# A change to a kernel

A Trainium2 kernel in raw Bass. Each change is traced through the code before it is run; then its result is given, and at the end why.

## The inputs

From the reference program:

~~~python
kernel_name = 'mk_dlrm_tower_d1_rec_r8_4334e6'
~~~

The reference program's inputs, by name, type and shape:

~~~text
dense_ctx: float32 [512, 16]
ids: int32 [512, 27]
tbl_0: float32 [125000, 128]
tbl_1: float32 [12500, 128]
tbl_2: float32 [12500, 128]
tbl_3: float32 [1250, 128]
tbl_4: float32 [12500, 128]
tbl_5: float32 [1000, 128]
tbl_6: float32 [12500, 128]
tbl_7: float32 [1250, 128]
tbl_8: float32 [1250, 128]
tbl_9: float32 [12500, 128]
tbl_10: float32 [1000, 128]
tbl_11: float32 [12500, 128]
tbl_12: float32 [1000, 128]
tbl_13: float32 [1250, 128]
tbl_14: float32 [12500, 128]
tbl_15: float32 [1250, 128]
tbl_16: float32 [1250, 128]
tbl_17: float32 [1250, 128]
tbl_18: float32 [1250, 128]
tbl_19: float32 [12500, 128]
tbl_20: float32 [1250, 128]
tbl_21: float32 [1250, 128]
tbl_22: float32 [1250, 128]
tbl_23: float32 [1000, 128]
tbl_24: float32 [1000, 128]
tbl_25: float32 [1000, 128]
tbl_26: float32 [1250, 128]
W_top1: float32 [367, 512]
b_top1: float32 [512]
W_top2: float32 [512, 256]
b_top2: float32 [256]
W_top3: float32 [256, 1]
~~~

## The kernel

This version passes the check below.

~~~python
import concourse.bass as bass
from concourse import mybir
from contextlib import ExitStack
def dlrm_tower(nc, dense_rows, ids, picked_ids, gathered_tables, picked_tables,
               w1_chunks, b1_cols, w2, b2_cols, w3_cols, out):
    fp32 = mybir.dt.float32
    fp32r = mybir.dt.float32r
    i32 = mybir.dt.int32
    ALU = mybir.AluOpType
    ACT = mybir.ActivationFunctionType
    P = 128
    FG = len(gathered_tables)
    FP, B = picked_ids.shape
    F = FG + FP
    D = gathered_tables[0].shape[1]
    T = B // P
    S = 4
    G = P // S
    QUADS = [list(range(f, min(f + 4, FG))) for f in range(0, FG, 4)]
    NQ = len(QUADS)
    GB = 4
    GU = 2 * GB
    U = G // GU
    J = F - 1
    DN = dense_rows.shape[0]
    NB = F // WIDTH
    NC = len(CHUNKS)
    PAIR_ROWS = [sum(WIDTH * (end - first) for b, first, end in chunk) for chunk in CHUNKS]
    ROWS = PAIR_ROWS[:NC - 1] + [PAIR_ROWS[NC - 1] + DN]
    N1 = w2.shape[0] // P
    N2 = w2.shape[1] // P
    ORDER = [0, 2, 1, 3]
    V = P
    CH = [t.shape[0] // V for t in picked_tables]
    CM = max(CH)
    WARM_UP = 10
    BY_ACT = [2] * FP
    HOT_SPLIT = 3
    PAUSE = 448
    TABLES = 3
    RING = 10
    DUE = [2, 3, 4, 5, 7, 8, 9, 10, 11]
    DURING_PICKS = len(DUE)
    ctx = ExitStack()
    with ctx:
        def sb(name, shape, dt=fp32):
            return ctx.enter_context(nc.sbuf_tensor(name, shape, dt))
        def pb(name, shape, dt=fp32):
            return ctx.enter_context(nc.psum_tensor(name, shape, dt))
        def sem(name):
            return ctx.enter_context(nc.semaphore(name))
        ids_sb = sb("ids_sb", [P, T, FG], i32)
        pick_ids = sb("pick_ids", [V, TABLES, B], i32)
        row_int = sb("row_int", [V, 2, CM], i32)
        row_no = sb("row_no", [V, 2, CM])
        table = sb("table", [V, TABLES, CM, D])
        parts = sb("parts", [V, 2, 2, CM, D], fp32r)
        hot = sb("hot", [V, 2, CM, B], fp32r)
        ident = sb("ident", [P, P])
        pause = sb("pause", [P, PAUSE])
        rows = sb("rows", [P, RING, 4, D])
        ET = sb("ET", [P, T, G, F, S])
        gram = sb("gram", [S * J, 2, S, F, G])
        zT = sb("zT", [P, T, NC, P])
        w1_sb = sb("w1_sb", [P, NC, N1 * P])
        w2_sb = sb("w2_sb", [P, N1, N2 * P])
        w3_sb = sb("w3_sb", [P, N2])
        b1_sb = sb("b1_sb", [P, N1])
        b2_sb = sb("b2_sb", [P, N2])
        h1 = sb("h1", [P, N1, P])
        h2 = sb("h2", [P, N2, P])
        y_sb = table[0:1, 0, 0:B // D, :].rearrange("o a d -> o (a d)")
        psT = pb("psT", [P, 2, 4, P])
        psG = pb("psG", [P, 2, 2, 512])
        psH = pb("psH", [P, 2, 4, P])
        def h1_psum(t, n):
            return psG[:, n // 2, n % 2, 0:P] if t == T - 1 else psH[:, n // 2, n % 2, :]
        def h2_psum(t, n):
            return psH[:, n, 2, :] if t == T - 1 else psH[:, 0, 2 + n, :]
        def y_psum(t):
            return psH[0:1, 0 if t == T - 1 else 1, 3, :]
        psP = psG[:, :, 0, :]
        psN = psH[:, 1, 0, 0:2 * CM].rearrange("p (x c) -> p x c", x=2)
        blocks = nc.dram_tensor("pair_blocks", (T, NB, S, J, WIDTH * G), fp32, kind="Internal").ap()
        ids_in = sem("ids_in")
        paused = sem("paused")
        ident_zero = sem("ident_zero")
        ident_ready = sem("ident_ready")
        w1_in = sem("w1_in")
        w2_in = sem("w2_in")
        small_in = sem("small_in")
        dense_in = sem("dense_in")
        gathered = [[sem(f"gathered_{t}_{q}") for q in range(NQ)] for t in range(T)]
        pick_ids_in = [sem(f"pick_ids_in_{k}") for k in range(FP)]
        row_int_ready = sem("row_int_ready")
        row_no_ready = sem("row_no_ready")
        table_in = [sem(f"table_in_{k}") for k in range(FP)]
        distance_ready = sem("distance_ready")
        last_hot_ready = sem("last_hot_ready")
        hot_ready = sem("hot_ready")
        high_ready = sem("high_ready")
        first_half_ready = sem("first_half_ready")
        low_ready = sem("low_ready")
        filled = sem("filled")
        picked = sem("picked")
        picked_out = sem("picked_out")
        et_dve = sem("et_dve")
        et_act = sem("et_act")
        multiplied = sem("multiplied")
        gram_dve = sem("gram_dve")
        gram_act = sem("gram_act")
        blocks_out = [sem(f"blocks_out_{t}") for t in range(T)]
        chunk_in = [[sem(f"chunk_in_{t}_{c}") for c in range(NC)] for t in range(T)]
        l1_done = sem("l1_done")
        l2_done = sem("l2_done")
        l3_done = sem("l3_done")
        h1_dve = sem("h1_dve")
        h1_act = sem("h1_act")
        h2_dve = sem("h2_dve")
        h2_act = sem("h2_act")
        y_ready = sem("y_ready")
        out_done = sem("out_done")
        def write_blocks(eng, t, s):
            src = gram[s:S * J:S, t % 2, s, :, :].rearrange("i (b j) g -> i b (j g)", b=NB)
            eng.dma_start(blocks[t, :, s, :, :].rearrange("b i x -> i b x"), src).then_inc(blocks_out[t], 16)
        def read_pairs(eng, t, c):
            r = 0
            for b, first, end in CHUNKS[c]:
                n = WIDTH * (end - first)
                src = blocks[t, b, :, first:end, :].rearrange("s i (j g) -> (i j) s g", g=G)
                eng.dma_start(zT[r:r + n, t, c, :].rearrange("r (s g) -> r s g", s=S), src).then_inc(chunk_in[t][c], 16)
                r += n
        def row_number(k, c):
            return row_no[:, int(CH[k] != min(CH)), c:c + 1]
        BY_DVE = [n >= DURING_PICKS and n % 2 == 0 for n in range(T * NQ)]
        def wait_copied(eng, n):
            if sum(BY_DVE[:n]):
                eng.wait_ge(et_dve, sum(BY_DVE[:n]))
            if n - sum(BY_DVE[:n]):
                eng.wait_ge(et_act, n - sum(BY_DVE[:n]))
        def quad_views(n):
            fs = QUADS[n % NQ]
            return (ET[:, n // NQ, :, fs[0]:fs[-1] + 1, :],
                    psT[:, n % 2, 0:len(fs), :].rearrange("d f (s g) -> d g f s", s=S))
        def unit_views(m, bank):
            t, u = divmod(m, U)
            g = GU * u + GB * bank
            return (gram[:, t % 2, :, :, g:g + GB].rearrange("p s j g -> p g j s"),
                    psG[0:S * J, m % 2, bank, 0:GB * S * F].rearrange("p (g j s) -> p g j s", j=F, s=S))
        def units(t):
            return [("unit", U * t + u) for u in range(U)]
        def quads(a, b):
            return [("quad", n) for n in range(a, b)]
        def mlp(t):
            return [("layer1", t), ("layer2", t), ("layer2_end", t)]
        steps = units(0) + quads(9, 10) + units(1) + quads(10, 12) + mlp(0) + units(2)
        steps += quads(12, 13) + [("layer3", 0)] + quads(13, 14) + mlp(1) + quads(14, 16) + [("layer3", 1)] + units(3)
        steps += mlp(2) + [("chunk", 0), ("layer3", T - 2), ("chunk", 1), ("chunk", 2),
("chunk", 3), ("relu1", T - 1), ("layer2", T - 1), ("layer3", T - 1)]
        block = ctx.enter_context(nc.Block())
        @block.sync
        def _(sp):
            sp.dma_start(ids_sb[:, :, :], ids).then_inc(ids_in, 16)
            for k in range(FP):
                if k >= TABLES:
                    sp.wait_ge(hot_ready, 2 * (k - TABLES + 1))
                    sp.wait_ge(last_hot_ready, sum(BY_ACT[:k - TABLES + 1]))
                if k >= 1:
                    sp.dma_start(pick_ids[:, k % TABLES, :], picked_ids[k].partition_broadcast(V)
                                 ).then_inc(pick_ids_in[k], 16)
                if k >= TABLES:
                    sp.wait_ge(low_ready, k - TABLES + 1)
                sp.dma_start(table[:, k % TABLES, 0:CH[k], :],
                             picked_tables[k].rearrange("(p c) d -> p c d", c=CH[k])).then_inc(table_in[k], 16)
            sp.dma_start(w1_sb[:, :, :], w1_chunks).then_inc(w1_in, 16)
            sp.dma_start(zT[PAIR_ROWS[NC - 1]:ROWS[NC - 1], :, NC - 1, :],
                         dense_rows.rearrange("k (t p) -> k t p", p=P)).then_inc(dense_in, 16)
            sp.dma_start(w2_sb[:, :, :], w2.rearrange("(k p) n -> p k n", p=P)).then_inc(w2_in, 16)
            sp.dma_start(b1_sb[:, :], b1_cols).then_inc(small_in, 16)
            sp.dma_start(b2_sb[:, :], b2_cols).then_inc(small_in, 16)
            sp.dma_start(w3_sb[:, :], w3_cols).then_inc(small_in, 16)
            for t in range(T):
                sp.wait_ge(gram_dve, U * (t + 1))
                sp.wait_ge(gram_act, U * (t + 1))
                for x in range(S if t < T - 1 else S // 2):
                    write_blocks(sp, t, x)
                sp.wait_ge(blocks_out[t], 16 * S)
                for c in range(NC) if t < T - 1 else (0, 2):
                    read_pairs(sp, t, c)
            sp.wait_ge(y_ready, T)
            sp.dma_start(out.rearrange("b o -> o b"), y_sb[:, :]).then_inc(out_done, 16)
            sp.wait_ge(out_done, 16)
        @block.gpsimd
        def _(pool):
            pool.memset(ident[:, :], 0.0).then_inc(ident_zero, 1)
            pool.wait_ge(ident_zero, 1)
            pool.affine_select(out=ident[:, :], in_=ident[:, :], compare_op=ALU.not_equal, fill=1.0, base=0,
                               pattern=[[-1, P]], channel_multiplier=1).then_inc(ident_ready, 1)
            for x, chunks in enumerate((min(CH), max(CH))):
                pool.iota(row_int[:, x, :], pattern=[[1, CM]], base=0, channel_multiplier=chunks
                          ).then_inc(row_int_ready, 1)
            pool.wait_ge(ids_in, 16)
            pauses = 0
            for n in range(T * NQ):
                t, q = divmod(n, NQ)
                if n >= RING:
                    pool.wait_ge(filled, n - RING + 1)
                for x, f in enumerate(QUADS[q]):
                    pool.indirect_dma_start(
                        out=rows[:, n % RING, x, :], out_offset=None, in_=gathered_tables[f],
                        in_offset=bass.IndirectOffsetOnAxis(ap=ids_sb[:, t, f:f + 1], axis=0),
                    ).then_inc(gathered[t][q], 16)
                    if pauses:
                        pool.wait_ge(paused, pauses)
                    pool.memset(pause[:, :], 0.0).then_inc(paused, 1)
                    pauses += 1
            pool.wait_ge(blocks_out[T - 1], 16 * S)
            read_pairs(pool, T - 1, 3)
            read_pairs(pool, T - 1, 1)
        @block.tensor
        def _(pe):
            def transposes(n):
                t, q = divmod(n, NQ)
                pe.wait_ge(gathered[t][q], 16 * len(QUADS[q]))
                if n >= 2:
                    wait_copied(pe, n - 1)
                for x, f in enumerate(QUADS[q]):
                    last = pe.transpose(psT[:, n % 2, x, :], rows[:, n % RING, x, :], ident[:, :])
                last.then_inc(filled, 1)
            def pick(k):
                if k >= 2:
                    pe.wait_ge(picked_out, k - 1)
                for x, ready in enumerate((high_ready, low_ready)):
                    if k == 0 and x == 0:
                        pe.wait_ge(first_half_ready, 1)
                    else:
                        pe.wait_ge(ready, k + 1)
                    for c in range(CH[k]):
                        if k == 0 and x == 0 and c == CH[k] // 2:
                            pe.wait_ge(high_ready, 1)
                        if x == 0:
                            own = CH[k] - BY_ACT[k]
                            if c < own:
                                pe.wait_ge(hot_ready, 2 * k + (1 if c < HOT_SPLIT else 2))
                            else:
                                pe.wait_ge(last_hot_ready, sum(BY_ACT[:k]) + c - own + 1)
                        last = pe.matmul(psP[:, k % 2, :], parts[:, k % 2, x, c, :], hot[:, k % 2, c, :],
                                         start=x == 0 and c == 0, stop=x == 1 and c == CH[k] - 1)
                last.then_inc(picked, 1)
            def product_unit(m):
                t, u = divmod(m, U)
                if u == 0:
                    wait_copied(pe, NQ * (t + 1))
                if m == 0:
                    pe.wait_ge(picked_out, FP)
                for x in range(GU):
                    if x % GB == 0 and m >= 2:
                        pe.wait_ge(gram_dve if x == 0 else gram_act, m - 1)
                    group = ET[:, t, GU * u + x, :, :].rearrange("d f s -> d (f s)")
                    o = psG[0:S * J, m % 2, x // GB, S * F * (x % GB):S * F * (x % GB + 1)]
                    last = pe.matmul(o, group[:, 0:S * J], group, start=True, stop=True)
                    if (x + 1) % GB == 0:
                        last.then_inc(multiplied, 1)
            def layer1(t):
                for c in range(NC):
                    pe.wait_ge(chunk_in[t][c], 16 * len(CHUNKS[c]))
                if t == 0:
                    pe.wait_ge(w1_in, 16)
                    pe.wait_ge(dense_in, 16)
                else:
                    pe.wait_ge(y_ready, t)
                for n in range(N1):
                    for c in range(NC):
                        last = pe.matmul(psH[:, n // 2, n % 2, :], w1_sb[0:ROWS[c], c, P * n:P * (n + 1)],
                                         zT[0:ROWS[c], t, c, :], start=c == 0, stop=c == NC - 1)
                    if n % 2 == 1:
                        last.then_inc(l1_done, 1)
            def last_layer1(c):
                if c == 0:
                    pe.wait_ge(gram_dve, U * T)
                    pe.wait_ge(gram_act, U * T)
                pe.wait_ge(chunk_in[T - 1][c], 16 * len(CHUNKS[c]))
                for n in ORDER:
                    last = pe.matmul(psG[:, n // 2, n % 2, 0:P], w1_sb[0:ROWS[c], c, P * n:P * (n + 1)],
                                     zT[0:ROWS[c], T - 1, c, :], start=c == 0, stop=c == NC - 1)
                    if c == NC - 1:
                        last.then_inc(l1_done, 1)
            def layer2(t, outputs):
                if t == 0:
                    pe.wait_ge(w2_in, 16)
                if t < T - 1:
                    pe.wait_ge(h1_dve, 2 * (t + 1))
                if t < T - 1:
                    order = [(k, n) for n in outputs for k in range(N1)]
                else:
                    order = [(k, n) for n in outputs for k in ORDER]
                first, end = order[0][0], order[-1][0]
                for k, n in order:
                    pe.wait_ge(h1_dve if k < 2 else h1_act, 2 * t + 1 + k % 2)
                    last = pe.matmul(h2_psum(t, n), w2_sb[:, k, P * n:P * (n + 1)], h1[:, k, :],
                                     start=k == first, stop=k == end)
                    if k == end:
                        last.then_inc(l2_done, 1)
            def layer3(t):
                if t == 0:
                    pe.wait_ge(small_in, 48)
                for k in range(N2):
                    if k == 1 and t == T - 1:
                        pe.wait_ge(h2_act, 1)
                    else:
                        pe.wait_ge(h2_dve, N2 * t + k + 1)
                    last = pe.matmul(y_psum(t), w3_sb[:, k:k + 1], h2[:, k, :], start=k == 0, stop=k == N2 - 1)
                last.then_inc(l3_done, 1)
            pe.wait_ge(ident_ready, 1)
            for x in range(WARM_UP):
                pe.matmul(psH[:, 0, 0, :], ident[:, :], ident[:, :], start=True, stop=True)
            for x in range(FP):
                pick(x)
                for n in range(DURING_PICKS):
                    if DUE[n] == x:
                        transposes(n)
            for step, x in steps:
                if step == "unit":
                    product_unit(x)
                elif step == "quad":
                    transposes(x)
                elif step == "layer1":
                    layer1(x)
                elif step == "layer2":
                    layer2(x, range(1 if x < T - 1 else N2))
                elif step == "layer2_end":
                    layer2(x, range(1, N2))
                elif step == "layer3":
                    layer3(x)
                elif step == "chunk":
                    last_layer1(x)
        @block.vector
        def _(dve):
            def quad_copy(n):
                if BY_DVE[n]:
                    dve.wait_ge(filled, n + 1)
                    dve.tensor_copy(*quad_views(n)).then_inc(et_dve, 1)
            def make_hot(k):
                dve.wait_ge(pick_ids_in[k], 16)
                if k >= 2:
                    dve.wait_ge(picked, k - 1)
                own = CH[k] - BY_ACT[k]
                for first, end in ((0, HOT_SPLIT), (HOT_SPLIT, own)):
                    shape = [V, end - first, B]
                    numbers = psN[:, int(CH[k] != min(CH)), first:end]
                    dve.tensor_tensor(hot[:, k % 2, first:end, :], pick_ids[:, k % TABLES, :].unsqueeze(1).to_broadcast(shape),
                                      numbers.unsqueeze(2).to_broadcast(shape), ALU.is_equal).then_inc(hot_ready, 1)
            def split_low(k):
                dve.wait_ge(high_ready, k + 1)
                dve.tensor_tensor(parts[:, k % 2, 1, 0:CH[k], :], table[:, k % TABLES, 0:CH[k], :],
                                  parts[:, k % 2, 0, 0:CH[k], :], ALU.subtract).then_inc(low_ready, 1)
            def unit_copies(m):
                if m // U >= 2:
                    dve.wait_ge(blocks_out[m // U - 2], 16 * S)
                dve.wait_ge(multiplied, 2 * m + 1)
                dve.tensor_copy(*unit_views(m, 0)).then_inc(gram_dve, 1)
            def relu1(t):
                for n in range(2):
                    dve.wait_ge(l1_done, 2 * t + 1 + (2 * n if t == T - 1 else 0))
                    dve.tensor_scalar(h1[:, n, :], h1_psum(t, n), b1_sb[:, n:n + 1], 0.0, ALU.add, ALU.max
                                      ).then_inc(h1_dve, 1)
            def relu2(t):
                if t < T - 1:
                    dve.wait_ge(l2_done, N2 * (t + 1))
                else:
                    dve.wait_ge(l2_done, N2 * t + 1)
                for n in range(N2 if t < T - 1 else 1):
                    dve.tensor_scalar(h2[:, n, :], h2_psum(t, n), b2_sb[:, n:n + 1], 0.0, ALU.add, ALU.max
                                      ).then_inc(h2_dve, 1)
            def take_y(t):
                dve.wait_ge(l3_done, t + 1)
                dve.tensor_copy(y_sb[:, P * t:P * (t + 1)], y_psum(t)).then_inc(y_ready, 1)
            dve.wait_ge(row_no_ready, 2)
            for k in range(FP):
                make_hot(k)
                split_low(k)
            dve.wait_ge(small_in, 48)
            for step, x in steps:
                if step == "unit":
                    unit_copies(x)
                elif step == "quad":
                    quad_copy(x)
                elif step in ("layer1", "relu1"):
                    relu1(x)
                elif step == "layer2_end" or step == "layer2" and x == T - 1:
                    relu2(x)
                elif step == "layer3":
                    take_y(x)
        @block.scalar
        def _(act):
            def quad_copy(n):
                if not BY_DVE[n]:
                    act.wait_ge(filled, n + 1)
                    act.copy(*quad_views(n)).then_inc(et_act, 1)
            def pick_copy(k):
                act.wait_ge(picked, k + 1)
                act.copy(ET[:, :, :, FG + k, :], psP[:, k % 2, :].rearrange("d (t s g) -> d t g s", t=T, s=S)
                         ).then_inc(picked_out, 1)
            def split_high(k):
                act.wait_ge(table_in[k], 16)
                if k >= 2:
                    act.wait_ge(picked, k - 1)
                half = CH[k] // 2
                if k == 0:
                    act.copy(parts[:, k % 2, 0, 0:half, :], table[:, k % TABLES, 0:half, :]).then_inc(first_half_ready, 1)
                    act.copy(parts[:, k % 2, 0, half:CH[k], :], table[:, k % TABLES, half:CH[k], :]).then_inc(high_ready, 1)
                else:
                    act.copy(parts[:, k % 2, 0, 0:CH[k], :], table[:, k % TABLES, 0:CH[k], :]).then_inc(high_ready, 1)
            def make_last_hot(k):
                act.wait_ge(pick_ids_in[k], 16)
                chunks = range(CH[k] - BY_ACT[k], CH[k])
                for c in chunks:
                    act.activation(hot[:, k % 2, c, :], pick_ids[:, k % TABLES, :], ACT.Abs, bias=row_number(k, c),
                                   scale=-1.0).then_inc(distance_ready, 1)
                for x, c in enumerate(chunks):
                    act.wait_ge(distance_ready, sum(BY_ACT[:k]) + x + 1)
                    act.activation(hot[:, k % 2, c, :], hot[:, k % 2, c, :], ACT.Relu, bias=1.0, scale=-1.0
                                   ).then_inc(last_hot_ready, 1)
            def unit_copies(m):
                if m // U >= 2:
                    act.wait_ge(blocks_out[m // U - 2], 16 * S)
                act.wait_ge(multiplied, 2 * m + 2)
                act.copy(*unit_views(m, 1)).then_inc(gram_act, 1)
                if m == U * T - 1:
                    act.wait_ge(gram_act, U * T)
                    act.wait_ge(gram_dve, U * T)
                    for x in range(S // 2, S):
                        write_blocks(act, T - 1, x)
            def relu1(t):
                for n in range(2, 4):
                    act.wait_ge(l1_done, 2 * t + 2 + (2 * (n - 2) if t == T - 1 else 0))
                    act.activation(h1[:, n, :], h1_psum(t, n), ACT.Relu, bias=b1_sb[:, n:n + 1]).then_inc(h1_act, 1)
            def last_relu2():
                act.wait_ge(l2_done, N2 * T)
                act.activation(h2[:, 1, :], h2_psum(T - 1, 1), ACT.Relu, bias=b2_sb[:, 1:2]).then_inc(h2_act, 1)
            act.dma_start(pick_ids[:, 0, :], picked_ids[0].partition_broadcast(V)).then_inc(pick_ids_in[0], 16)
            act.wait_ge(row_int_ready, 2)
            act.copy(row_no[:, :, :], row_int[:, :, :]).then_inc(row_no_ready, 1)
            act.copy(psN, row_int[:, :, :]).then_inc(row_no_ready, 1)
            act.wait_ge(row_no_ready, 2)
            split_high(0)
            make_last_hot(0)
            for x in range(FP):
                if x + 1 < FP:
                    split_high(x + 1)
                    make_last_hot(x + 1)
                pick_copy(x)
                for n in range(DURING_PICKS):
                    if DUE[n] == x:
                        quad_copy(n)
            act.wait_ge(small_in, 48)
            for step, x in steps:
                if step == "unit":
                    unit_copies(x)
                elif step == "quad":
                    quad_copy(x)
                elif step in ("layer1", "relu1"):
                    relu1(x)
                elif step == "layer2" and x == T - 1:
                    last_relu2()
def feature_order(sizes, picked):
    by_size = sorted(range(len(sizes)), key=lambda f: (-sizes[f], f))
    gather, pick = by_size[:-picked], by_size[-picked:]
    return gather, pick[::-1]
def chunk_rows(features, n_dense):
    n = len(features)
    def pair(i, j):
        a, b = sorted((features[i], features[j]))
        return a * n - a * (a + 1) // 2 + b - a - 1 if i < j else -1
    chunks = [[pair(i, j) for b, first, end in chunk for i in range(first, end)
               for j in range(WIDTH * b, WIDTH * (b + 1))] for chunk in CHUNKS]
    chunks[-1] += [n * (n - 1) // 2 + x for x in range(n_dense)]
    return [c + [-1] * (128 - len(c)) for c in chunks]
PICKED = 12
WIDTH = 9
CHUNKS = [[(2, 0, 14)], [(1, 0, 14)], [(0, 0, 8), (1, 14, 17)], [(2, 14, 26)]]
def kernel(**inputs):
    import numpy as np
    import concourse.bacc as bacc
    from concourse.bass_utils import run_bass_kernel_spmd
    def columns(v):
        return np.ascontiguousarray(np.asarray(v).reshape(-1, 128).T)
    ids = np.asarray(inputs["ids"])
    n_dense = inputs["dense_ctx"].shape[1]
    gather, pick = feature_order([inputs[f"tbl_{f}"].shape[0] for f in range(ids.shape[1])], PICKED)
    w1 = np.asarray(inputs["W_top1"])
    w1_chunks = np.zeros((128, len(CHUNKS), w1.shape[1]), w1.dtype)
    for c, chunk in enumerate(chunk_rows(gather + pick, n_dense)):
        for p, row in enumerate(chunk):
            if row >= 0:
                w1_chunks[p, c] = w1[row]
    arrays = {
        "in_dense": np.ascontiguousarray(np.asarray(inputs["dense_ctx"]).T),
        "in_ids": np.ascontiguousarray(ids[:, gather].reshape(-1, 128, len(gather)).transpose(1, 0, 2)),
        "in_picked_ids": np.ascontiguousarray(ids[:, pick].T),
        "in_w1": w1_chunks,
        "in_b1": columns(inputs["b_top1"]),
        "in_w2": np.ascontiguousarray(inputs["W_top2"]),
        "in_b2": columns(inputs["b_top2"]),
        "in_w3": columns(inputs["W_top3"]),
    }
    for f in gather + pick:
        table = np.asarray(inputs[f"tbl_{f}"])
        if f in pick:
            table = np.concatenate([table, np.zeros((-len(table) % 128, table.shape[1]), table.dtype)])
        arrays[f"in_tbl_{f}"] = np.ascontiguousarray(table)
    nc = bacc.Bacc("TRN2", target_bir_lowering=False, num_devices=1)
    aps = {name: nc.dram_tensor(name, a.shape, mybir.dt.from_np(a.dtype), kind="ExternalInput").ap()
           for name, a in arrays.items()}
    out = nc.dram_tensor("out_y", (ids.shape[0], 1), mybir.dt.float32, kind="ExternalOutput").ap()
    dlrm_tower(nc, aps["in_dense"], aps["in_ids"], aps["in_picked_ids"],
               [aps[f"in_tbl_{f}"] for f in gather], [aps[f"in_tbl_{f}"] for f in pick],
               aps["in_w1"], aps["in_b1"], aps["in_w2"], aps["in_b2"], aps["in_w3"], out)
    r = run_bass_kernel_spmd(nc, [arrays], core_ids=[0])
    return r.results[0]["out_y"]
~~~

## The check

Each version is built for the chip and then run in the instruction-level simulator with its race detector on. The run must end, and the outputs must be finite and agree with the reference within bounds. A version can fail by a data race, a semaphore race, a deadlock, NaN or inf, wrong values, a read of memory that it has not written, or a refusal by the build. The simulator fills memory that was never written with NaN and refuses most reads of bytes that still belong to an earlier tile.

## Change 1, to the kernel above

~~~diff
--- before.py
+++ after.py
@@ -36,10 +36,10 @@
     WARM_UP = 10
     BY_ACT = [2] * FP
     HOT_SPLIT = 3
-    PAUSE = 448
+    PAUSE = 320
     TABLES = 3
     RING = 10
-    DUE = [2, 3, 4, 5, 7, 8, 9, 10, 11]
+    DUE = [2, 3, 5, 5, 7, 8, 10, 10, 11]
     DURING_PICKS = len(DUE)
     ctx = ExitStack()
     with ctx:
@@ -60,7 +60,7 @@
         pause = sb("pause", [P, PAUSE])
         rows = sb("rows", [P, RING, 4, D])
         ET = sb("ET", [P, T, G, F, S])
-        gram = sb("gram", [S * J, 2, S, F, G])
+        gram = sb("gram", [P, 2, S, F, G])
         zT = sb("zT", [P, T, NC, P])
         w1_sb = sb("w1_sb", [P, NC, N1 * P])
         w2_sb = sb("w2_sb", [P, N1, N2 * P])
@@ -81,9 +81,11 @@
             return psH[0:1, 0 if t == T - 1 else 1, 3, :]
         psP = psG[:, :, 0, :]
         psN = psH[:, 1, 0, 0:2 * CM].rearrange("p (x c) -> p x c", x=2)
-        blocks = nc.dram_tensor("pair_blocks", (T, NB, S, J, WIDTH * G), fp32, kind="Internal").ap()
+        blocks = nc.dram_tensor("pair_blocks", (T, NB, S, P // S, WIDTH * G), fp32, kind="Internal").ap()
         ids_in = sem("ids_in")
         paused = sem("paused")
+        gram0_zero = sem("gram0_zero")
+        gram1_zero = sem("gram1_zero")
         ident_zero = sem("ident_zero")
         ident_ready = sem("ident_ready")
         w1_in = sem("w1_in")
@@ -121,7 +123,7 @@
         y_ready = sem("y_ready")
         out_done = sem("out_done")
         def write_blocks(eng, t, s):
-            src = gram[s:S * J:S, t % 2, s, :, :].rearrange("i (b j) g -> i b (j g)", b=NB)
+            src = gram[s:P:S, t % 2, s, :, :].rearrange("i (b j) g -> i b (j g)", b=NB)
             eng.dma_start(blocks[t, :, s, :, :].rearrange("b i x -> i b x"), src).then_inc(blocks_out[t], 16)
         def read_pairs(eng, t, c):
             r = 0
@@ -145,7 +147,7 @@
         def unit_views(m, bank):
             t, u = divmod(m, U)
             g = GU * u + GB * bank
-            return (gram[:, t % 2, :, :, g:g + GB].rearrange("p s j g -> p g j s"),
+            return (gram[0:S * J, t % 2, :, :, g:g + GB].rearrange("p s j g -> p g j s"),
                     psG[0:S * J, m % 2, bank, 0:GB * S * F].rearrange("p (g j s) -> p g j s", j=F, s=S))
         def units(t):
             return [("unit", U * t + u) for u in range(U)]
@@ -153,7 +155,7 @@
             return [("quad", n) for n in range(a, b)]
         def mlp(t):
             return [("layer1", t), ("layer2", t), ("layer2_end", t)]
-        steps = units(0) + quads(9, 10) + units(1) + quads(10, 12) + mlp(0) + units(2)
+        steps = units(0) + quads(9, 10) + units(1) + quads(10, 11) + mlp(0) + quads(11, 12) + units(2)
         steps += quads(12, 13) + [("layer3", 0)] + quads(13, 14) + mlp(1) + quads(14, 16) + [("layer3", 1)] + units(3)
         steps += mlp(2) + [("chunk", 0), ("layer3", T - 2), ("chunk", 1), ("chunk", 2),
 ("chunk", 3), ("relu1", T - 1), ("layer2", T - 1), ("layer3", T - 1)]
@@ -182,7 +184,7 @@
             for t in range(T):
                 sp.wait_ge(gram_dve, U * (t + 1))
                 sp.wait_ge(gram_act, U * (t + 1))
-                for x in range(S if t < T - 1 else S // 2):
+                for x in range(S):
                     write_blocks(sp, t, x)
                 sp.wait_ge(blocks_out[t], 16 * S)
                 for c in range(NC) if t < T - 1 else (0, 2):
@@ -199,6 +201,9 @@
             for x, chunks in enumerate((min(CH), max(CH))):
                 pool.iota(row_int[:, x, :], pattern=[[1, CM]], base=0, channel_multiplier=chunks
                           ).then_inc(row_int_ready, 1)
+            pool.wait_ge(row_int_ready, 2)
+            pool.memset(gram[96:P, 1, :, :, :], 0.0).then_inc(gram1_zero, 1)
+            pool.wait_ge(gram1_zero, 1)
             pool.wait_ge(ids_in, 16)
             pauses = 0
             for n in range(T * NQ):
@@ -375,11 +380,14 @@
             def take_y(t):
                 dve.wait_ge(l3_done, t + 1)
                 dve.tensor_copy(y_sb[:, P * t:P * (t + 1)], y_psum(t)).then_inc(y_ready, 1)
+            dve.memset(gram[96:P, 0, :, :, :], 0.0).then_inc(gram0_zero, 1)
             dve.wait_ge(row_no_ready, 2)
             for k in range(FP):
                 make_hot(k)
                 split_low(k)
             dve.wait_ge(small_in, 48)
+            dve.wait_ge(gram0_zero, 1)
+            dve.wait_ge(gram1_zero, 1)
             for step, x in steps:
                 if step == "unit":
                     unit_copies(x)
@@ -426,11 +434,6 @@
                     act.wait_ge(blocks_out[m // U - 2], 16 * S)
                 act.wait_ge(multiplied, 2 * m + 2)
                 act.copy(*unit_views(m, 1)).then_inc(gram_act, 1)
-                if m == U * T - 1:
-                    act.wait_ge(gram_act, U * T)
-                    act.wait_ge(gram_dve, U * T)
-                    for x in range(S // 2, S):
-                        write_blocks(act, T - 1, x)
             def relu1(t):
                 for n in range(2, 4):
                     act.wait_ge(l1_done, 2 * t + 2 + (2 * (n - 2) if t == T - 1 else 0))
@@ -454,6 +457,8 @@
                     if DUE[n] == x:
                         quad_copy(n)
             act.wait_ge(small_in, 48)
+            act.wait_ge(gram0_zero, 1)
+            act.wait_ge(gram1_zero, 1)
             for step, x in steps:
                 if step == "unit":
                     unit_copies(x)
~~~

### Trace

**Step 1. The hunks in order.**
- `PAUSE` 448 to 320: the width of the `pause` memset.
- `DUE` becomes `[2, 3, 5, 5, 7, 8, 10, 10, 11]`: the picks after which quads 0..8 are transposed and copied (`psT`, `filled`, `et_act`).
- `gram` grows from S*J to 128 partitions.
- `blocks` grows from J to P // S rows per (t, b, s).
- New semaphores `gram0_zero` and `gram1_zero`.
- `write_blocks` takes `gram[s:P:S, ...]`.
- `unit_views` slices `gram[0:S * J, ...]`.
- `steps`: quad 11 moves from before `mlp(0)` to after it.
- SP issues all S block writes for every t; ACT's last two are removed along with their waits.
- Pool zeroes `gram[96:P, 1]`, DVE zeroes `gram[96:P, 0]`; DVE and ACT wait on both.

**Step 2. Sizes.** The chunks use b = 0, 1, 2 with WIDTH 9, and end reaches 26, so F = 27 and J = 26. FP = 12, FG = 15, NQ = 4. S*J = 104, G = 32, U = 4. The loops below use T = 4, which fits the literal quads 9..15 and units 0..3 in `steps`. `gram` costs 2*4*27*32*4 = 27648 bytes per partition both before and after, while `pause` shrinks by 512 bytes, so SBUF demand falls.

**Step 3. Block writes.** For s = 0, `gram[0:128:4]` takes partitions 0, 4, ..., 124; for s = 3 it takes 3, ..., 127. Each is 32 rows, so the source is 32 x 3 x 288. The destination `blocks[t, :, s, :, :]` is 3 x 32 x 288, rearranged to 32 x 3 x 288. Shapes agree, and the partition step sits in dim 0, as the Trainium skill's DMA page requires. Product row f*4+s still means i = f, since the stationary operand is the first 104 columns of `(f s)`.

**Step 4. Does the read side still find its rows?** `read_pairs` takes `blocks[t, b, :, first:end, :]` with end at most 26. Within it i steps 288 and j steps 32, so `(i j)` merges because 9*32 = 288. Only the s stride changes, from 26*288 to 32*288, and the tensor shape carries it. Rows 26..31 are written and never read. The weight rows do not depend on them.

**Step 5. Are partitions 104..127 written before the DMA reads them?** The memsets cover 96..127 over all s, j, g of slots 0 and 1. Unit copies cover 0..103 for every s and j, with g = 8u..8u+3 by DVE and 8u+4..8u+7 by ACT, hence all 32 g after four units. Every byte of `gram[s:P:S, t % 2, s]` has a writer. For t = 2 and 3 the padding rows remain zero, since nothing else touches them.

**Step 6. Order of memset against unit copy, which overlap on 96..103.** DVE's memset increments `gram0_zero`; Pool's increments `gram1_zero`. Before `for step, x in steps`, both DVE and ACT execute `wait_ge(gram0_zero, 1)` and `wait_ge(gram1_zero, 1)`. DVE even waits on its own memset; the Vector page says the per-op DRAIN is not a data-visibility fence. SP's read at t = 0 needs `gram_dve` 4 and `gram_act` 4, both incremented after those waits, so it inherits the ordering. Each new semaphore has one increment of 1, so no wait is ambiguous.

**Step 7. Legality of the memsets.** Start partition 96, 32 partitions, fp32, SBUF, on Pool and DVE. Pool touches no PSUM. Neither has an input, so the quadrant-mismatch hang does not arise. Pool's added waits are met by its own iotas and its own memset; no other engine is involved, and gathers start a little later.

**Step 8. Slot reuse.** Unit 8 (t = 2) writes slot 0 after `blocks_out[0]` reaches 64: four SP DMAs of 16. Unit 12 waits for `blocks_out[1]` at 64, also four. At t = 3 the SP loop is now `range(S)`, giving 64, and the ACT loop is gone, so the count is neither short nor doubled. SP and Pool both wait for 64 before `read_pairs`. Before those writes SP holds `gram_dve` 16 and `gram_act` 16.

**Step 9. What rested on ACT's removed waits?** After unit 15 ACT goes to `relu1(2)`, which waits for `l1_done` 6 from PE; `layer1(2)` follows `layer2(1)` on PE, whose matmuls complete in order, so old `h1[:, 2:4]` readers are finished. `psG` reuse is guarded by PE itself: `last_layer1(0)` waits for `gram_dve` and `gram_act` at U*T. `last_relu2` writes `h2[:, 1]` after `l2_done` 8, which follows `layer3(2)` on PE. Nothing leaned on the removed pair.

**Step 10. The new DUE.** Could two quads at one pick block each other?
- x = 2: quad 0. x = 3: quad 1.
- x = 5: PE runs pick 5, then quads 2 and 3. Quad 2 needs `et_act` 1, quad 3 needs 2; ACT supplied both at x = 2 and 3. ACT at x = 5 copies 2 then 3 after `pick_copy(5)`.
- x = 10: quad 6 needs copies 0..4, quad 7 needs 0..5, all done by x = 8.
- x = 11: quad 8 needs copies 0..6, made by ACT at x = 10.

PE's pick 6 needs `high_ready` 7, which ACT issues at x = 5 before those quad copies. Pick 11 likewise has `split_high(11)` ahead of quads 6 and 7 on ACT. The list is nondecreasing, so both engines keep order 0..8. Gathers 0..9 need no `filled`. No cycle.

**Step 11. Quad 11 after mlp(0).** BY_DVE holds for 10, 12, 14. PE order: quad 10, mlp(0), quad 11, units 8..11. Quad 11 needs copies 0..9: `et_act` 10, given by ACT's quad 9 before mlp(0). It writes psT bank 1, last read by quad 9; DVE's copy of quad 10 is in bank 0. ACT runs `relu1(0)` and then copies quad 11, matching PE. Unit 8 needs `et_dve` 1 and `et_act` 11, both produced earlier in the list. Quad 12 then needs `et_dve` 1 and `et_act` 10.

mlp(0) itself needs chunks of t = 0, which SP reads after units 0..3; SP is not behind quad 11. Pool's gather 11 needs `filled` 2, long met, and gather 15 needs 6.

**Step 12. PAUSE.** `sb("pause", [P, PAUSE])` and the memset both use the constant. The `paused` counts are unchanged; only timing moves, and every gather use waits on its own semaphore.

**Step 13. Weighing.** No fault survives. The riskiest new access is the DMA read of gram partitions 104..127, closed by the memsets together with DVE's and ACT's `wait_ge(gram0_zero, 1)` and `wait_ge(gram1_zero, 1)` ahead of `gram_dve` and `gram_act`. The forecast is that the version will pass.

Verdict before the run: it passes the check (chance of passing: 95 in 100).

### Result

The version passed the check. It also gave the right result on a Trainium2 chip.

## Why change 1 passed

A near version failed with a data race:

~~~text
RaceCondition: Serialization hazard (Pool instruction with Q7 core 6 writing SBUF partitions 96-111 then Pool instruction with Q7 core 0 writing SBUF partitions 96-111): the earlier instruction is Pool instruction #9 and engine Pool is only synchronized with Pool instructions through #5 when the current instruction issues; two Q7 cores both reading, or both writing, the same 16 SBUF partitions at the same time can corrupt data and hang the Pool engine (seen on trn2 hardware). Make the Pool engine wait for the earlier instruction's completion before it issues the current one.
Earlier instruction:
[cut]
~~~

From that version to this one:

~~~diff
--- before.py
+++ after.py
@@ -85,5 +85,6 @@
         ids_in = sem("ids_in")
         paused = sem("paused")
-        gram_zero = sem("gram_zero")
+        gram0_zero = sem("gram0_zero")
+        gram1_zero = sem("gram1_zero")
         ident_zero = sem("ident_zero")
         ident_ready = sem("ident_ready")
@@ -201,5 +202,7 @@
                 pool.iota(row_int[:, x, :], pattern=[[1, CM]], base=0, channel_multiplier=chunks
                           ).then_inc(row_int_ready, 1)
-            pool.memset(gram[96:P, 1, :, :, :], 0.0).then_inc(gram_zero, 1)
+            pool.wait_ge(row_int_ready, 2)
+            pool.memset(gram[96:P, 1, :, :, :], 0.0).then_inc(gram1_zero, 1)
+            pool.wait_ge(gram1_zero, 1)
             pool.wait_ge(ids_in, 16)
             pauses = 0
@@ -378,5 +381,5 @@
                 dve.wait_ge(l3_done, t + 1)
                 dve.tensor_copy(y_sb[:, P * t:P * (t + 1)], y_psum(t)).then_inc(y_ready, 1)
-            dve.memset(gram[96:P, 0, :, :, :], 0.0).then_inc(gram_zero, 1)
+            dve.memset(gram[96:P, 0, :, :, :], 0.0).then_inc(gram0_zero, 1)
             dve.wait_ge(row_no_ready, 2)
             for k in range(FP):
@@ -384,5 +387,6 @@
                 split_low(k)
             dve.wait_ge(small_in, 48)
-            dve.wait_ge(gram_zero, 2)
+            dve.wait_ge(gram0_zero, 1)
+            dve.wait_ge(gram1_zero, 1)
             for step, x in steps:
                 if step == "unit":
@@ -454,5 +458,6 @@
                         quad_copy(n)
             act.wait_ge(small_in, 48)
-            act.wait_ge(gram_zero, 2)
+            act.wait_ge(gram0_zero, 1)
+            act.wait_ge(gram1_zero, 1)
             for step, x in steps:
                 if step == "unit":
~~~

The place where it could most easily have broken is Pool's own queue. `pool.memset(gram[96:P, 1, :, :, :], 0.0)` starts at partition 96, so Q7 core 0 serves 96-111. The iotas into `row_int` start at partition 0, so there core 6 serves 96-111.

The line that keeps them apart is `pool.wait_ge(row_int_ready, 2)`, met only when both iotas have completed. The near version lacks it. Its message reports core 6 and then core 0 writing 96-111, with Pool synchronized only through an older Pool instruction. That fits an iota, likely the second, followed by the `gram` memset; the message shown does not name the pair.

The same conflict waits on the other side: the `pause` memsets start at 0, so core 6 would follow core 0. `pool.wait_ge(gram1_zero, 1)` closes that; its absence alone was not run. Splitting `gram_zero` matters because DVE also incremented it: a Pool wait for 1 could have been met by DVE's memset.

The rule comes from the message: Pool must wait for the earlier instruction before a different core writes the same 16 partitions. The Trainium skill's GPSIMD page supports it in part: consecutive Pool instructions are not a barrier between cores, though its stated case is a stale read.

The trace in hindsight. The forecast was right. The recount agrees: `gram` is 27648 bytes per partition, `blocks_out` reaches 64 from four SP writes, quad 11 needs `et_act` 10, and unit 8 needs `et_dve` 1 and `et_act` 11.

The gap is step 7. It checks that Pool's added waits are met, but not what they order: it never maps cores to partitions for the iotas, the `gram` memset and the `pause` memsets. Step 13 accordingly ranks the DMA read of 104..127 as riskiest. Steps 5, 6 and 8 do close the written-bytes, overlap and count risks. T = 4 in step 2 is only fitted to `steps`, though `T = B // P` with the printed 512 rows of `ids` gives it. The pass, and the chip run, settle the reordered quads and the removed ACT writes for this program.

To carry over. When a Pool instruction with a nonzero start partition is placed among Pool instructions that start at 0, map Q7 cores from each operand's start and check for a completion wait on both sides wherever different cores touch the same 16 partitions.
